# A change to a kernel

A Trainium2 kernel in raw Bass. Each change is traced through the code before it is run; then its result is given, and at the end why.

## The inputs

From the reference program:

~~~python
kernel_name = 'mk_vit_tower_d1_tok_img1024_r4_d0eb12'
~~~

The reference program's inputs, by name, type and shape:

~~~text
x: float32 [8, 3, 256, 256]
L0_tok_scharr: float32 [2, 1, 3, 3]
L0_attn_Wq: float32 [256, 256]
L0_attn_bq: float32 [256]
L0_attn_Wk: float32 [256, 256]
L0_attn_bk: float32 [256]
L0_attn_Wv: float32 [256, 256]
L0_attn_bv: float32 [256]
L0_attn_Wp: float32 [16, 16]
L0_ffn_ln_gamma: float32 [256]
L0_ffn_ln_beta: float32 [256]
L0_ffn_fc1_q: int32 [256, 1024]
L0_ffn_fc1_scales: float32 [2, 1024]
L0_ffn_fc1_bias: float32 [1024]
L0_ffn_fc2_q: int32 [1024, 256]
L0_ffn_fc2_scales: float32 [8, 256]
L0_ffn_fc2_bias: float32 [256]
~~~

## The kernel

This version passes the check below. Parts that the changes do not touch are left out, as marked.

~~~python
import concourse.bass as bass
from concourse import mybir
from contextlib import ExitStack
def vit_tower_kernel(nc, x, scharr, Wq, bq, Wk, bk, Wv, bv, Wp, ln_gamma, ln_beta,
                     fc1_q, fc1_scales, fc1_bias, fc2_q, fc2_scales, fc2_bias, out):
    fp32 = mybir.dt.float32
    fp32r = mybir.dt.float32r
    i32 = mybir.dt.int32
    ALU = mybir.AluOpType
    ACT = mybir.ActivationFunctionType
    AX = mybir.AxisListType
    P = 128
    B, C, N, E = x.shape
    NT = N // P
    KE = E // P
    D = Wp.shape[0]
    HEADS = E // D
    HPT = P // D
    F = fc1_q.shape[1]
    FT = F // P
    PAIRS = B // 2
    COLS = 2 * N
    EPS = 1e-5
    GRAY = (0.2989, 0.587, 0.114)
    Q_SCALE = float(D) ** -0.5
    SPLIT = 3 * D
    MROW = 96
    KSTACK = MROW + 2
    VW = D + 1
    OROWS = 32
    KB = 1024
    base = (nc.sbuf_base + 63) // 64 * 64
    def at(name, kb, shape, dt):
        size = 4
        for n in shape[1:]:
            size *= n
        assert base + int(kb * KB) + size <= nc.sbuf_usable_end, name
        return nc.alloc_sbuf_tensor_at(name, shape, dt, offset=base + int(kb * KB))
    hid = at("hid", 0, [P, PAIRS, NT, 2, E], fp32)
    ident = at("ident", 16, [P, P], fp32)
    stats = at("stats", 16.5, [P, 4, 6], fp32)
    mv = at("mv", 16.625, [P, 4, 2], fp32)
    rstd = at("rstd", 16.75, [P, 4], fp32)
    mhalf = at("mhalf", 16.8125, [P, 4], fp32)
    vareps = at("vareps", 16.875, [P, 4], fp32)
# ... lines 46 to 68 left out
    xr = at("xr", 25, [P, 2, C, NT, E], fp32)
    gray = at("gray", 37, [P, 2, NT, E], fp32)
    gray_h = at("gray_h", 41, [P, NT, 2, E + 2], fp32r)
# ... lines 72 to 81 left out
    xn = at("xn", 66, [P, NT, 2, E], fp32)
# ... lines 83 to 89 left out
    vals = at("vals", 100, [P, 4, NT, HEADS * VW + 16], fp32)
# ... lines 91 to 94 left out
    qs = at("qs", 133.25, [P, 2, HEADS, N], fp32r)
# ... lines 96 to 98 left out
    masks = at("masks", 117.25, [P, 3, P], fp32)
    band = at("band", 119, [P, 2, 3, P], fp32)
# ... lines 101 to 117 left out
    qk_dram = nc.dram_tensor("qk_parts", [PAIRS, 2, 2, E, COLS], fp32).ap()
    ctx = ExitStack()
    with ctx:
        def bank(name):
            return ctx.enter_context(nc.psum_tensor(name, [P, COLS], fp32))
        def sem(name):
            return ctx.enter_context(nc.semaphore(name))
# ... lines 125 to 140 left out
        s_zero = sem("zeroed")
        s_zeros = sem("zeros_ready")
        s_border = sem("gray_borders_zeroed")
        s_ones = sem("stacks_preset")
# ... lines 145 to 151 left out
        s_dv = sem("vector_chain")
        s_pl = sem("pool_chain")
        s_gray = sem("gray_split")
        s_grayp = sem("gray_ready")
        s_grayh = sem("gray_high_ready")
        s_edges = sem("edges_added")
        s_mv = sem("moments_ready")
        s_rstd = sem("rstd_ready")
        s_xn = sem("xn_ready")
# ... lines 161 to 190 left out
        turns = []
        def tok_turns(p):
            turns.extend(("tok", p, i) for i in range(2 * NT))
        def xt_turns(p):
            turns.extend(("xt", p, i) for i in range(KE))
        def qkv_turns(p):
            turns.extend(("qkv", p, i) for i in range(6))
        QKV = [(0, 0), (1, 0), None, (0, 1), (1, 1), None]
        tok_turns(0)
        xt_turns(0)
        qkv_turns(0)
        tok_turns(1)
        AT_AV_LAST, AT_NEG1, AT_OUT, AT_NEG0 = 1, 2, (3, 4), 9
        AT_XT, AT_QKV = (5, 6), (8, 9, 11, 12, 13, 14)
        AT_TOK = (5, 7, 10, 12)
        AT_AV = (5, 9, 13)
        AT_B1, AT_N3, AT_FC1 = 12, 6, (9, 11, 13)
        AT_NORM = (5, 8, 10, 13)
        def has_xt(s):
            return s % 2 == 1 and (s + 1) // 2 < PAIRS
        def has_tok(s):
            return s % 2 == 0 and s >= 2 and s // 2 + 1 < PAIRS
        for s in range(B + 2):
            for i in range(HEADS):
# ... lines 215 to 221 left out
                    turns.append(("qkv", (s + 1) // 2, AT_QKV.index(i)))
                if has_tok(s) and i in AT_TOK:
                    turns.append(("tok", s // 2 + 1, AT_TOK.index(i)))
                if i == AT_NEG0 and s < B:
                    turns.append(("neg", s, 0))
                if s == B - 1 and i == AT_B1:
                    turns.append(("b1", 0, 0))
# ... lines 229 to 234 left out
        def misc(key):
            return mi[turn[key] % 2]
        def wait_filled(eng, key):
            n = turn[key]
            eng.wait_ge(s_fill[n % 2], n // 2 + 1)
        def wait_freed(eng, key):
            n = turn[key]
            if n >= 2:
                eng.wait_ge(s_free[n % 2], n // 2)
        def wait_read(eng, key):
            n = turn[key]
            eng.wait_ge(s_free[n % 2], n // 2 + 1)
        def filled(key):
            return s_fill[turn[key] % 2]
        def freed(key):
            return s_free[turn[key] % 2]
        block = ctx.enter_context(nc.Block())
        @block.sync
        def _(eng):
            def load_x(b):
                if b >= 2:
                    eng.wait_ge(s_grayp, b - 1)
                eng.dma_start(xr[:, b % 2], x[b].rearrange("c (t p) w -> p c t w", p=P)).then_inc(s_x[b % 2], 16)
            def store_qk(p, i):
                n = 4 * p + i
                op, m = (i % 2, i // 2)
                wait_read(eng, ("qkv", p, i + i // 2))
                for part, src in enumerate((qk_h, qk_l)):
                    eng.dma_start(qk_dram[p, op, part, m * P:(m + 1) * P, :], src[:, n % 2, :].bitcast(fp32)).then_inc(s_store[n % 2], 16)
            def load_qk(b, half):
                p = b // 2
# ... lines 266 to 269 left out
                else:
                    eng.wait_ge(s_ones, 4)
                cols = slice((b % 2) * N, (b % 2 + 1) * N)
                for dst, op, parts in ((qs, 0, (0, 1, 0)), (ks, 1, (0, 0, 1))):
# ... lines 274 to 277 left out
            def pass_neg(b, half):
                u = 2 * b + half
                wait_read(eng, ("neg", b, half))
                if b >= 2:
                    eng.wait_ge(s_p2, HEADS * (b - 2) + 8 * (half + 1))
                for part in range(2):
                    eng.dma_start(qs[MROW + part:MROW + part + 1, b % 2, half * HPT:(half + 1) * HPT, :].bitcast(fp32),
                                  negrow[part * HPT:(part + 1) * HPT, u % 2, :].bitcast(fp32)).then_inc(s_nld[half], 16)
            def load_ffn(layer, part):
                q, sc, tiles = ((fc1_q, fc1_scales, KE), (fc2_q, fc2_scales, FT))[layer]
                lo, hi = (part % 2) * tiles // 2, (part % 2 + 1) * tiles // 2
                n = KE * F // tiles
                if part < 2:
                    dst, src = wraw, q.rearrange("(k p) n -> p k n", p=P)[:, lo:hi]
                    eng.dma_start(dst[:, lo * n:hi * n].rearrange("p (k n) -> p k n", k=hi - lo), src).then_inc(s_wraw, 16)
                else:
                    src = sc[lo:hi].rearrange("(a g) n -> a (g n)", a=1).broadcast_to([P, (hi - lo) * n])
                    eng.dma_start(wscale[:, lo * n:hi * n], src).then_inc(s_wraw, 16)
            eng.dma_start(s_all[:], scharr.rearrange("k o a b -> o (k a b)").broadcast_to([P, 18])).then_inc(s_scharr, 16)
            load_x(0)
# ... lines 298 to 301 left out
            for i, src in enumerate((bq, bk)):
                eng.dma_start(qk_bcol[:, i, :], src.rearrange("(m p) -> p m", p=P), allow_slow_non_contiguous=True).then_inc(s_wpd, 16)
            eng.dma_start(wv_src[:], Wv.rearrange("(k p) n -> p k n", p=P)).then_inc(s_wld, 16)
            for t in range(NT):
# ... lines 306 to 308 left out
            for dst, src in ((gamma, ln_gamma), (beta, ln_beta), (b1col, fc1_bias)):
                eng.dma_start(dst[:], src.rearrange("(m p) -> p m", p=P), allow_slow_non_contiguous=True).then_inc(s_small, 16)
            for j in range(4):
                eng.dma_start(b2[:, j, :], fc2_bias.rearrange("(a n) -> a n", a=1).broadcast_to([P, E])).then_inc(s_small, 16)
# ... lines 313 to 320 left out
            for s in range(B + 1):
# ... lines 322 to 347 left out
                if s == 4:
                    wait_filled(eng, ("tok", PAIRS - 1, 2 * NT - 1))
                    load_ffn(0, 0)
                if s == 7:
                    load_ffn(1, 2)
                    load_ffn(1, 3)
            for p in range(PAIRS):
                for h in range(2):
                    u = 2 * p + h
                    eng.wait_ge(s_osb, u + 1)
                    for b in range(2):
                        dst = out[2 * p + b, h * P:(h + 1) * P, :]
                        eng.dma_start(dst, osb[:, u % 2, b * E:(b + 1) * E]).then_inc(s_out[u % 2], 16)
            for r in range(2):
                eng.wait_ge(s_out[r], 32 * PAIRS)
        @block.gpsimd
        def _(eng):
            chain = [0]
            def link(ins):
                chain[0] += 1
                ins.then_inc(s_pl, 1)
                eng.wait_ge(s_pl, chain[0])
            eng.memset(ident[:], 0.0).then_inc(s_zero, 1)
            eng.wait_ge(s_zero, 1)
            eng.affine_select(out=ident[:], in_=ident[:], compare_op=ALU.not_equal, fill=1.0,
                              base=0, pattern=[[-1, P]], channel_multiplier=1).then_inc(s_ident, 1)
# ... lines 374 to 386 left out
            for q in (0, 32, 64):
                for c in range(C):
                    rows = halo_m[q:q + 32]
                    link(eng.affine_select(out=rows, in_=rows, compare_op=ALU.not_equal, fill=GRAY[c],
                                           base=-6 * c, pattern=[[-3, NT], [-1, 3]], channel_multiplier=1))
            eng.memset(halo[96:128].bitcast(fp32), 0.0).then_inc(s_zero, 1)
            eng.wait_ge(s_zero, 2)
            eng.wait_ge(s_wpd, 48)
            diag = wp_diag[:].rearrange("p (h e) -> p h e", e=D)
# ... lines 396 to 398 left out
                              base=D - 1, pattern=[[D, HPT], [0, D]], channel_multiplier=-1).then_inc(s_diag, 1)
            eng.wait_ge(s_diag, 1)
            eng.memset(mhalf[:], -0.5).then_inc(s_zero, 1)
            eng.memset(vals[:], 1.0).then_inc(s_zero, 1)
            for b in range(2):
                eng.memset(qs[:, b].bitcast(fp32), 0.0).then_inc(s_ones, 1)
            def rstd_of(mv_t, ve, dst, ready, n, done):
                eng.wait_ge(ready, n)
                link(eng.tensor_scalar(ve[:], mv_t[:, :, 1], EPS, 1.0, ALU.add, ALU.mult))
                eng.tensor_tensor(dst[:], ve[:], mhalf[:], ALU.pow).then_inc(done, 1)
            def gray_image(b):
                p = b // 2
                eng.wait_ge(s_x[b % 2], 16 * (b // 2 + 1))
                g = gray[:, b % 2]
                if b >= 2:
                    eng.wait_ge(s_gray, b - 1)
                ch = [xr[:, b % 2, c] for c in range(C)]
                link(eng.tensor_scalar(g, ch[0], GRAY[0], 0.0, ALU.mult, ALU.add))
                for c in range(1, C):
                    link(eng.tensor_scalar(ch[c], ch[c], GRAY[c], 0.0, ALU.mult, ALU.add))
                    ins = eng.tensor_tensor(g, g, ch[c], ALU.add)
                    if c < C - 1:
                        link(ins)
                ins.then_inc(s_grayp, 1)
                eng.wait_ge(s_grayp, b + 1)
                if p >= 1:
                    wait_filled(eng, ("tok", p - 1, 2 * NT - 1))
                eng.tensor_scalar(gray_h[:, :, b % 2, 1:E + 1], g, 1.0, 0.0, ALU.mult, ALU.add).then_inc(s_grayh, 1)
            def add_attention(b):
                for t in range(NT):
                    u = NT * b + t
                    wait_read(eng, ("out", b, t))
                    h = hid[:, b // 2, t, b % 2, :]
                    eng.tensor_tensor(h, h, att[:, u % 2, :], ALU.add).then_inc(s_h2, 1)
            rstd_of(mv, vareps, rstd, s_mv, 1, s_rstd)
            gray_image(2)
            gray_image(3)
            rstd_of(mv, vareps, rstd, s_mv, 2, s_rstd)
            for s in range(1, B + 2):
                if s == B:
                    eng.wait_ge(s_wraw, 128)
                    eng.wait_ge(s_w1r, 2)
                    wait_filled(eng, ("b1", 0, 0))
                    link(eng.tensor_scalar(wfull[:], wraw[:], -128.0, 0.5, ALU.add, ALU.mult))
                    eng.tensor_tensor(wfull[:], wfull[:], wscale[:], ALU.mult).then_inc(s_w1f, 1)
                if s >= 2:
                    add_attention(s - 2)
# ... lines 446 to 450 left out
                    gray_image(s + 3)
                    gray_image(s + 4)
                if s in (2, 4):
                    rstd_of(mv, vareps, rstd, s_mv, s // 2 + 2, s_rstd)
                if s == 6:
                    eng.wait_ge(s_wraw, 64)
                    link(eng.tensor_scalar(wfull[:], wraw[:], -128.0, 1.0, ALU.add, ALU.mult))
                    eng.tensor_tensor(wfull[:], wfull[:], wscale[:], ALU.mult).then_inc(s_w1f, 1)
            eng.wait_ge(s_small, 16 * 7)
            link(eng.tensor_scalar(b2[:], b2[:], 0.5, 0.0, ALU.mult, ALU.add))
            for p in range(PAIRS):
# ... lines 462 to 465 left out
                link(eng.tensor_tensor(r, hid[:, p].rearrange("p t b e -> p (t b e)"), xp[p % 2][:].rearrange("p t b e -> p (t b e)"), ALU.add))
                eng.tensor_tensor(r, r, b2[:].rearrange("p j e -> p (j e)"), ALU.add).then_inc(s_res, 1)
                if p + 2 < PAIRS:
                    rstd_of(mv, vareps, rstd, s_mv2, p + 3, s_rs2)
                    rstd_of(mv3, vareps3, rstd3, s_mv3, p + 3, s_rs3)
        @block.vector
        def _(eng):
            chain = [0]
            def link(ins):
                chain[0] += 1
                ins.then_inc(s_dv, 1)
                eng.wait_ge(s_dv, chain[0])
            for g in (gray_h, gray_l):
                for c in (0, E + 1):
                    eng.memset(g[:, :, :, c:c + 1].bitcast(fp32), 0.0).then_inc(s_border, 1)
            eng.wait_ge(s_scharr, 16)
            eng.wait_ge(s_masks, 3)
            for k in range(2):
                for dx in range(3):
                    for dy in range(3):
                        w = s_all[:, 9 * k + 3 * dy + dx:9 * k + 3 * dy + dx + 1]
                        if dy == 0:
                            link(eng.tensor_scalar(band[:, k, dx], masks[:, dy], w, None, ALU.mult))
                        else:
                            link(eng.scalar_tensor_tensor(out=band[:, k, dx], in0=masks[:, dy], scalar=w,
                                                          in1=band[:, k, dx], op0=ALU.mult, op1=ALU.add))
            link(eng.tensor_scalar(band_h[:], band[:], 0.5, None, ALU.mult))
            eng.scalar_tensor_tensor(out=band_l[:].rearrange("p k d j -> p (k d j)"), in0=band[:].rearrange("p k d j -> p (k d j)"),
                                     scalar=0.5, in1=band_h[:].rearrange("p k d j -> p (k d j)").bitcast(fp32),
                                     op0=ALU.mult, op1=ALU.subtract).then_inc(s_band, 1)
            def gray_first(b):
                eng.wait_ge(s_x[b % 2], 16)
                g = gray[:, b % 2]
                link(eng.tensor_scalar(g, xr[:, b % 2, 0], GRAY[0], None, ALU.mult))
                link(eng.scalar_tensor_tensor(out=g, in0=xr[:, b % 2, 1], scalar=GRAY[1], in1=g, op0=ALU.mult, op1=ALU.add))
                eng.scalar_tensor_tensor(out=g, in0=xr[:, b % 2, 2], scalar=GRAY[2], in1=g, op0=ALU.mult, op1=ALU.add).then_inc(s_grayp, 1)
                eng.wait_ge(s_grayp, b + 1)
                eng.tensor_scalar(gray_h[:, :, b % 2, 1:E + 1], g, 1.0, None, ALU.mult).then_inc(s_grayh, 1)
            def gray_low(b):
                eng.wait_ge(s_grayh, b + 1)
                eng.tensor_tensor(gray_l[:, :, b % 2, 1:E + 1], gray[:, b % 2], gray_h[:, :, b % 2, 1:E + 1].bitcast(fp32),
                                  ALU.subtract).then_inc(s_gray, 1)
            gray_first(0)
            gray_low(0)
            gray_first(1)
            gray_low(1)
            eng.wait_ge(s_zero, 2)
            for t in range(NT):
                dy = 2 if t == 0 else 0
# ... lines 515 to 520 left out
                                          op0=ALU.mult, op1=ALU.subtract))
            eng.wait_ge(s_halo_h, 2)
            eng.tensor_tensor(halo[64:96], halo_x[:], halo[0:32].bitcast(fp32), ALU.subtract).then_inc(s_halo_w, 1)
            link(eng.memset(halo_b[:].bitcast(fp32), 0.0))
            for t in range(NT):
                edge = P - 1 if t == 0 else 0
                link(eng.tensor_copy(halo_b[:, t, :, edge], halo_wh[:, 2 * t:2 * t + 2].bitcast(fp32)))
# ... lines 528 to 534 left out
            for op in range(2):
# ... lines 536 to 540 left out
                eng.scalar_tensor_tensor(out=wqk_l[:, :, cols], in0=folded, scalar=scale, in1=wqk_h[:, :, cols].bitcast(fp32),
                                         op0=ALU.mult, op1=ALU.subtract).then_inc(s_wready, 1)
                eng.wait_ge(s_fold, 3)
                eng.tensor_scalar(qk_bias[:, op], p1[2][:, KE * op:KE * (op + 1)], scale, None, ALU.mult).then_inc(s_wready, 1)
            def edges(p, t):
                wait_read(eng, ("tok", p, 2 * t))
                wait_read(eng, ("tok", p, 2 * t + 1))
                h = hid[:, p, t].rearrange("p b e -> p (b e)")
                eng.tensor_tensor(h, h, absd[:, :], ALU.add).then_inc(s_edges, 1)
            def moments(src, st, m, done):
                for j in range(4):
                    ins = eng.bn_stats(st[:, j, :], src[:, j // 2, j % 2, :])
                link(ins)
                for j in range(4):
                    ins = eng.bn_aggr(m[:, j, :], st[:, j, :])
                ins.then_inc(done, 1)
            def tok_moments(p):
                eng.wait_ge(s_edges, NT * (p + 1))
                moments(hid[:, p], stats, mv, s_mv)
            def normalise(dst, src, m, r, done):
                for j in range(4):
                    ins = eng.tensor_scalar(dst[:, j // 2, j % 2, :], src[:, j // 2, j % 2, :], m[:, j, 0:1], r[:, j:j + 1],
                                            ALU.subtract, ALU.mult)
                ins.then_inc(done, 1)
            def tok_normalise(p):
                eng.wait_ge(s_rstd, p + 1)
                if p >= 1:
                    wait_filled(eng, ("xt", p - 1, KE - 1))
                normalise(xn, hid[:, p], mv, rstd, s_xn)
            def low_part(key, n_hi, dst, src_hi, bias=None):
                wait_filled(eng, key)
                eng.wait_ge(s_hi, n_hi)
                if bias is None:
                    ins = eng.tensor_tensor(dst, misc(key)[:, :], src_hi.bitcast(fp32), ALU.subtract)
                else:
                    ins = eng.scalar_tensor_tensor(out=dst, in0=misc(key)[:, :], scalar=bias, in1=src_hi.bitcast(fp32),
                                                   op0=ALU.add, op1=ALU.subtract)
                ins.then_inc(freed(key), 1)
            def xt_low(p, kf):
                low_part(("xt", p, kf), 6 * p + kf + 1, xt_l[:, kf], xt_h[:, kf])
            def qkv_out(p, i):
                key = ("qkv", p, i)
                if QKV[i] is None:
                    b = 2 * p + i // 3
                    wait_filled(eng, key)
                    if b >= 4:
                        eng.wait_ge(s_av, 4 * (b - 3))
                    for t in range(NT):
                        dst = vals[:, b % 4, t, 0:HEADS * VW].rearrange("p (h v) -> p h v", v=VW)[:, :, 0:D]
                        src = misc(key)[:, t * E:(t + 1) * E].rearrange("p (h d) -> p h d", d=D)
                        ins = eng.tensor_tensor(dst, src, bv2[:, t].rearrange("p (h d) -> p h d", d=D), ALU.add)
                        if t == 0:
                            link(ins)
                    ins.then_inc(freed(key), 1)
                else:
                    op, m = QKV[i]
                    n = 4 * p + op + 2 * m
                    low_part(key, 6 * p + 2 + op + 2 * m + 1, qk_l[:, n % 2], qk_h[:, n % 2], qk_bias[:, op, m:m + 1])
            def split_max(b, half):
                u = 2 * b + half
                eng.wait_ge(s_max, HEADS * b + 8 * (half + 1))
                if u >= 1:
                    wait_filled(eng, ("neg", (u - 1) // 2, (u - 1) % 2))
                src = negmax[:, :, half * 8:(half + 1) * 8]
                link(eng.tensor_copy(negsplit[:, :, 0].bitcast(fp32r), src))
                eng.tensor_tensor(negsplit[:, :, 1], src, negsplit[:, :, 0], ALU.subtract).then_inc(s_split, 1)
            def neg_rows(b, half):
                u = 2 * b + half
                key = ("neg", b, half)
                wait_filled(eng, key)
                if u >= 2:
                    eng.wait_ge(s_nld[half], 32 * b)
                eng.tensor_copy(negrow[:, u % 2], misc(key)[0:16, 0:N]).then_inc(freed(key), 1)
            def scale_out(b, t):
                u = NT * b + t
                key = ("out", b, t)
                wait_filled(eng, key)
                v = misc(key)[:, :].rearrange("p (h r) -> p h r", r=OROWS)
                if b >= 1:
                    wait_read(eng, ("out", b - 1, t))
                link(eng.reciprocal(recip[:, t], v[:, :, D]))
                if u >= 2:
                    eng.wait_ge(s_h2, u - 1)
                eng.tensor_tensor(att[:, u % 2, :].rearrange("p (h d) -> p h d", d=D), v[:, :, 0:D],
                                  recip[:, t].unsqueeze(2).broadcast_to([P, HEADS, D]), ALU.mult).then_inc(freed(key), 1)
            def ffn_norm(p, part):
                if part == 0:
# ... lines 628 to 642 left out
            def nt_low(p):
                for kf in range(KE):
                    low_part(("n3", p, kf), 6 * PAIRS + KE * p + kf + 1, nt_l[p % 2][:, kf], nt_h[p % 2][:, kf])
            def y_low(p, f):
                n = FT * p + f
                eng.wait_ge(s_silu, n + 1)
                eng.tensor_tensor(y_l[:, p % 2, f], yf[:, n % 2], y_h[:, p % 2, f].bitcast(fp32), ALU.subtract).then_inc(s_y, 1)
            def add_residual(p, h):
                u = 2 * p + h
                eng.wait_ge(s_f2, 2 * (u + 1))
                eng.wait_ge(s_res, p + 1)
                if u >= 2:
                    eng.wait_ge(s_out[u % 2], 32 * (u // 2))
                eng.tensor_tensor(osb[:, u % 2], p2[u % 2][:, :], res[:, p % 2, 2 * h:2 * h + 2].rearrange("p j e -> p (j e)"),
                                  ALU.add).then_inc(s_osb, 1)
            for t in range(NT):
                edges(0, t)
            tok_moments(0)
            tok_normalise(0)
            for kf in range(KE):
                xt_low(0, kf)
            for i in range(6):
                qkv_out(0, i)
            gray_low(2)
            gray_low(3)
            for t in range(NT):
                edges(1, t)
            for s in range(B + 2):
                if s >= 1 and s <= B:
                    split_max(s - 1, 1)
                for i in range(HEADS):
# ... lines 674 to 681 left out
                        scale_out(s - 2, AT_OUT.index(i - 1))
                    if has_xt(s):
                        p = (s + 1) // 2
                        if s == 1 and i == 0:
                            tok_moments(p)
                        if s == 1 and i == 2:
                            tok_normalise(p)
                        if i - 1 in AT_XT:
                            xt_low(p, AT_XT.index(i - 1))
                        if i - 1 in AT_QKV:
                            qkv_out(p, AT_QKV.index(i - 1))
                    if has_tok(s):
                        p = s // 2 + 1
                        if i == 1:
                            gray_low(2 * p)
                            gray_low(2 * p + 1)
                        if i == AT_TOK[1] + 1:
                            edges(p, 0)
                        if i == AT_TOK[3] + 1:
                            edges(p, 1)
                            tok_moments(p)
                        if i == 15:
                            tok_normalise(p)
                    if s < B and i == 7:
                        split_max(s, 0)
                    if s < B and i == AT_NEG0 + 1:
                        neg_rows(s, 0)
                    if s == B - 1 and i in (5, 13):
# ... lines 710 to 714 left out
                        eng.scalar_tensor_tensor(out=w1_l[:, k], in0=src, scalar=cols, in1=w1_h[:, k].bitcast(fp32),
                                                 op0=ALU.mult, op1=ALU.subtract).then_inc(s_w1r, 1)
                    if s in (B - 2, B) and i in AT_NORM:
                        ffn_norm(s // B, AT_NORM.index(i))
# ... lines 719 to 725 left out
                    if s == B - 1 and i == AT_B1 + 1:
                        key = ("b1", 0, 0)
                        wait_filled(eng, key)
                        eng.tensor_tensor(b1[:], misc(key)[:, 0:FT], b1col[:], ALU.add).then_inc(freed(key), 1)
            for p in range(PAIRS + 1):
                for f in range(FT):
# ... lines 732 to 740 left out
        def _(eng):
            eng.wait_ge(s_cleared, 1)
            for t in range(NT):
                row = P if t == 0 else P - 1
                for dx in range(3):
                    lo, hi = max(0, 1 - dx), E - max(0, dx - 1)
                    first = 3 * t + dx
                    eng.dma_start(halo_x[first:first + 6 * C - 5:6, :, lo:hi],
                                  x[:, :, row, lo + dx - 1:hi + dx - 1].rearrange("b c w -> c b w")).then_inc(s_halo, 16)
            for op in range(2):
                eng.wait_ge(s_wt, op + 1)
# ... lines 752 to 757 left out
            for b in range(2):
                eng.activation(ks[:, b], wide, ACT.Identity, bias=onecol[:]).then_inc(s_ones, 1)
            def edge(p, i):
                key = ("tok", p, i)
                t = i // 2
                wait_filled(eng, key)
                if i % 2 == 0:
                    if NT * p + t >= 1:
                        eng.wait_ge(s_edges, NT * p + t)
                    dst = absd[:]
                else:
                    dst = hid[:, p, t].rearrange("p b e -> p (b e)")
                eng.activation(dst, misc(key)[:, :], ACT.Abs).then_inc(freed(key), 1)
            def xt_high(p, kf):
                key = ("xt", p, kf)
                wait_filled(eng, key)
                if p >= 1:
                    wait_filled(eng, ("qkv", p - 1, 5))
                eng.activation(xt_h[:, kf], misc(key)[:, :], ACT.Copy).then_inc(s_hi, 1)
            def qk_high(p, i):
                if QKV[i] is None:
                    return
                op, m = QKV[i]
                n = 4 * p + op + 2 * m
                key = ("qkv", p, i)
                wait_filled(eng, key)
                if n >= 2:
                    eng.wait_ge(s_store[n % 2], 32 * (n // 2))
                eng.activation(qk_h[:, n % 2], misc(key)[:, :], ACT.Identity, bias=qk_bias[:, op, m:m + 1]).then_inc(s_hi, 1)
            def exp_head(b, i):
                n = HEADS * b + i
                eng.wait_ge(s_p2, n + 1)
                if n >= 8:
                    eng.wait_ge(s_av, (n - 8) // 4 + 1)
                eng.activation(probs[:, n % 8], p2[n % 2][:, :], ACT.Exp).then_inc(s_exp, 1)
            def copy_av(b, g):
                eng.wait_ge(s_av, 4 * b + g + 1)
                if g == 0 and b >= 1:
                    wait_filled(eng, ("out", b - 1, NT - 1))
                eng.activation(otr[:, g], av[:, 0:N], ACT.Copy).then_inc(s_ot, 1)
            def nt_high(p):
                for kf in range(KE):
                    key = ("n3", p, kf)
                    wait_filled(eng, key)
                    if p >= 2:
                        eng.wait_ge(s_f1, FT * (p - 1))
                    eng.activation(nt_h[p % 2][:, kf], misc(key)[:, :], ACT.Copy).then_inc(s_hi, 1)
# ... lines 805 to 808 left out
            eng.wait_ge(s_wready, 5)
            for i in range(6):
                qk_high(0, i)
            for i in range(2 * NT):
                edge(1, i)
            for s in range(B + 2):
                for i in range(HEADS):
# ... lines 816 to 822 left out
                        xt_high((s + 1) // 2, AT_XT.index(i))
                    if has_xt(s) and i in AT_QKV:
                        qk_high((s + 1) // 2, AT_QKV.index(i))
                    if has_tok(s) and i in AT_TOK:
                        edge(s // 2 + 1, AT_TOK.index(i))
                    if s == B and i == AT_N3:
                        nt_high(0)
            eng.activation(unused[:], onecol[:], ACT.Silu)
            wait_read(eng, ("b1", 0, 0))
            for p in range(PAIRS):
                for f in range(FT):
# ... lines 834 to 839 left out
                    if n >= 2:
                        eng.wait_ge(s_y, n - 1)
                    eng.activation(yf[:, n % 2], src, ACT.Silu, bias=b1[:, f:f + 1]).then_inc(s_silu, 1)
                    if f == 3 and p + 1 < PAIRS:
                        nt_high(p + 1)
        @block.tensor
        def _(eng):
            def product(dst, pairs, more_after=False):
                steps = [(l, r) for (lh, ll), (rh, rl) in pairs for l, r in ((lh, rh), (ll, rh), (lh, rl))]
                for i, (l, r) in enumerate(steps):
                    ins = eng.matmul(dst, l, r, start=i == 0, stop=i == len(steps) - 1 and not more_after)
                return ins
            def tok(p, i):
                t, k = i // 2, i % 2
                key = ("tok", p, i)
                wait_freed(eng, key)
                if i == 0:
                    eng.wait_ge(s_gray, 2 * (p + 1))
                dst = misc(key)[:, :].rearrange("p (b e) -> p b e", b=2)
                product(dst, [((band_h[:, k, dx], band_l[:, k, dx]),
                               (gray_h[:, t, :, dx:dx + E], gray_l[:, t, :, dx:dx + E])) for dx in range(3)], more_after=True)
                eng.matmul(dst, halo_b[:, t, k], halo[:, 2 * p:2 * p + 2, :], start=False, stop=True).then_inc(filled(key), 1)
            def xt(p, kf):
                key = ("xt", p, kf)
                wait_freed(eng, key)
                if kf == 0:
                    eng.wait_ge(s_xn, p + 1)
                for b in range(2):
                    for t in range(NT):
                        c = (NT * b + t) * P
                        ins = eng.transpose(misc(key)[:, c:c + P], xn[:, t, b, kf * P:(kf + 1) * P], ident[:])
                ins.then_inc(filled(key), 1)
            def qkv(p, i):
                key = ("qkv", p, i)
                wait_freed(eng, key)
                if i == 0:
                    for kf in range(KE):
                        wait_read(eng, ("xt", p, kf))
                if QKV[i] is None:
                    bb = i // 3
                    for t in range(NT):
                        c = (NT * bb + t) * P
                        ins = product(misc(key)[:, t * E:(t + 1) * E],
                                      [((xt_h[:, kf, c:c + P], xt_l[:, kf, c:c + P]), (wqk_h[:, kf, 2 * E:], wqk_l[:, kf, 2 * E:]))
                                       for kf in range(KE)])
                else:
                    op, m = QKV[i]
                    c = op * E + m * P
                    ins = product(misc(key)[:, :], [((wqk_h[:, kf, c:c + P], wqk_l[:, kf, c:c + P]), (xt_h[:, kf], xt_l[:, kf]))
                                                    for kf in range(KE)])
                ins.then_inc(filled(key), 1)
            def scores_by_query(b, i):
                n = HEADS * b + i
                if i % 8 == 0:
                    eng.wait_ge(s_load[b % 2][i // 8], 16 * 6 * (b // 2 + 1))
                if n >= 3:
                    eng.wait_ge(s_max, n - 2)
                t = i % 2
                for j in range(2):
                    h = i - t + j
                    ins = eng.matmul(p1[n % 3][:, j * N:(j + 1) * N], qs[0:MROW, b % 2, h, t * P:(t + 1) * P],
                                     ks[0:MROW, b % 2, h, :], start=True, stop=True)
                ins.then_inc(s_p1, 1)
            def scores_by_key(b, h):
                n = HEADS * b + h
                if h % 8 == 0:
                    eng.wait_ge(s_nld[h // 8], 32 * (b + 1))
                if n >= 2:
                    eng.wait_ge(s_exp, n - 1)
                for t in range(NT):
                    ins = eng.matmul(p2[n % 2][:, t * N:(t + 1) * N], ks[0:KSTACK, b % 2, h, t * P:(t + 1) * P],
                                     qs[0:KSTACK, b % 2, h, :], start=True, stop=True)
                ins.then_inc(s_p2, 1)
# ... lines 913 to 926 left out
            def neg(b, half):
                key = ("neg", b, half)
                wait_freed(eng, key)
                eng.wait_ge(s_split, 2 * b + half + 1)
                for t in range(NT):
                    ins = eng.transpose(misc(key)[0:16, t * P:(t + 1) * P], negsplit[:, t].rearrange("p r h -> p (r h)"), ident[:])
                ins.then_inc(filled(key), 1)
            def out_rows(b, t):
                key = ("out", b, t)
                wait_freed(eng, key)
                eng.wait_ge(s_ot, 4 * (b + 1))
                for g in range(4):
                    ins = eng.transpose(misc(key)[:, g * P:(g + 1) * P], otr[:, g, t * P:(t + 1) * P], ident[:])
                ins.then_inc(filled(key), 1)
            def n3_transposed(p):
                for kf in range(KE):
                    key = ("n3", p, kf)
                    wait_freed(eng, key)
                    eng.wait_ge(s_n3, p + 1)
                    for j in range(4):
                        ins = eng.transpose(misc(key)[:, j * P:(j + 1) * P], n3[p % 2][:, j // 2, j % 2, kf * P:(kf + 1) * P], ident[:])
                    ins.then_inc(filled(key), 1)
            def fc2(p, j):
                u = 2 * p + j // 2
                if j == 0:
                    eng.wait_ge(s_y, FT * (p + 1))
                if u >= 2 and j % 2 == 0:
                    eng.wait_ge(s_osb, u - 1)
                rows = slice(j * P, (j + 1) * P)
                product(p2[u % 2][:, (j % 2) * E:(j % 2 + 1) * E],
                        [((y_h[:, p % 2, f, rows], y_l[:, p % 2, f, rows]), (w2_h[:, f], w2_l[:, f])) for f in range(FT)])\
                    .then_inc(s_f2, 1)
            def fc1(p, f):
                n = FT * p + f
                if f == 0:
                    for k in range(KE):
                        wait_read(eng, ("n3", p, k))
                if n >= 3:
                    eng.wait_ge(s_silu, n - 2)
                product(p1[n % 3][:, :], [((w1_h[:, k, f * P:(f + 1) * P], w1_l[:, k, f * P:(f + 1) * P]), (nt_h[p % 2][:, k], nt_l[p % 2][:, k]))
                                                 for k in range(KE)]).then_inc(s_f1, 1)
# ... lines 968 to 995 left out
            eng.wait_ge(s_wready, 5)
            for i in range(6):
                qkv(0, i)
            for i in range(2 * NT):
                tok(1, i)
            for s in range(B + 2):
                for i in range(HEADS):
# ... lines 1003 to 1015 left out
                        xt((s + 1) // 2, AT_XT.index(i))
                    if has_xt(s) and i in AT_QKV:
                        qkv((s + 1) // 2, AT_QKV.index(i))
                    if has_tok(s) and i in AT_TOK:
                        tok(s // 2 + 1, AT_TOK.index(i))
                    if i == AT_NEG0 and s < B:
                        neg(s, 0)
# ... lines 1023 to 1051 left out
_INS = ['x', 'L0_tok_scharr', 'L0_attn_Wq', 'L0_attn_bq', 'L0_attn_Wk', 'L0_attn_bk', 'L0_attn_Wv', 'L0_attn_bv', 'L0_attn_Wp',
        'L0_ffn_ln_gamma', 'L0_ffn_ln_beta', 'L0_ffn_fc1_q', 'L0_ffn_fc1_scales', 'L0_ffn_fc1_bias', 'L0_ffn_fc2_q',
        'L0_ffn_fc2_scales', 'L0_ffn_fc2_bias']
def kernel(**inputs):
# ... lines 1056 to 1061 left out
    for name in _INS:
        a = _np.ascontiguousarray(inputs[name])
        arrays[f"in_{name}"] = a
        args.append(nc.dram_tensor(f"in_{name}", a.shape, _mybir.dt.from_np(a.dtype), kind="ExternalInput").ap())
    args.append(nc.dram_tensor("out_0", (8, 256, 256), _mybir.dt.float32, kind="ExternalOutput").ap())
# ... lines 1067 to 1070 left out
~~~

## The check

Each version is built for the chip and then run in the instruction-level simulator with its race detector on. The run must end, and the outputs must be finite and agree with the reference within bounds. A version can fail by a data race, a semaphore race, a deadlock, NaN or inf, wrong values, a read of memory that it has not written, or a refusal by the build. The simulator fills memory that was never written with NaN and refuses most reads of bytes that still belong to an earlier tile. The race detector takes semaphore waits and drains, with what follows from them, as order. Queue order serves between TensorE's matmuls and transposes, except in the row-tile case below; on another engine it does not order a compute instruction's write after an earlier compute instruction's read, whatever the distance. It also counts as data races, when nothing orders them, two engines on one PSUM bank and 32-partition quadrant, reads included; two matmuls from different row tiles of one tiling mode into one bank and quadrant; and two Pool instructions in which different Q7 cores both read or both write the same 16 partitions, the cores being counted from each operand's start partition. A wait on an engine's compute instruction covers its earlier compute instructions. Most reads of SBUF or PSUM bytes last written under another tensor's name are refused, padding included.

## Change 1, to the kernel above

~~~diff
--- before.py
+++ after.py
@@ -199,10 +199,11 @@
         tok_turns(0)
         xt_turns(0)
         qkv_turns(0)
-        tok_turns(1)
+        turns.extend([("tok", 1, 0), ("tok", 1, 1)])
         AT_AV_LAST, AT_NEG1, AT_OUT, AT_NEG0 = 1, 2, (3, 4), 9
         AT_XT, AT_QKV = (5, 6), (8, 9, 11, 12, 13, 14)
         AT_TOK = (5, 7, 10, 12)
+        AT_TOK1 = (2, 6)
         AT_AV = (5, 9, 13)
         AT_B1, AT_N3, AT_FC1 = 12, 6, (9, 11, 13)
         AT_NORM = (5, 8, 10, 13)
@@ -222,6 +223,8 @@
                     turns.append(("qkv", (s + 1) // 2, AT_QKV.index(i)))
                 if has_tok(s) and i in AT_TOK:
                     turns.append(("tok", s // 2 + 1, AT_TOK.index(i)))
+                if s == 0 and i in AT_TOK1:
+                    turns.append(("tok", 1, 2 + AT_TOK1.index(i)))
                 if i == AT_NEG0 and s < B:
                     turns.append(("neg", s, 0))
                 if s == B - 1 and i == AT_B1:
@@ -399,13 +402,12 @@
                               base=D - 1, pattern=[[D, HPT], [0, D]], channel_multiplier=-1).then_inc(s_diag, 1)
             eng.wait_ge(s_diag, 1)
             eng.memset(mhalf[:], -0.5).then_inc(s_zero, 1)
-            eng.memset(vals[:], 1.0).then_inc(s_zero, 1)
-            for b in range(2):
-                eng.memset(qs[:, b].bitcast(fp32), 0.0).then_inc(s_ones, 1)
-            def rstd_of(mv_t, ve, dst, ready, n, done):
+            def rstd_of(mv_t, ve, dst, ready, n, done, js=slice(0, 4)):
                 eng.wait_ge(ready, n)
-                link(eng.tensor_scalar(ve[:], mv_t[:, :, 1], EPS, 1.0, ALU.add, ALU.mult))
-                eng.tensor_tensor(dst[:], ve[:], mhalf[:], ALU.pow).then_inc(done, 1)
+                link(eng.tensor_scalar(ve[:, js], mv_t[:, js, 1], EPS, 1.0, ALU.add, ALU.mult))
+                eng.tensor_tensor(dst[:, js], ve[:, js], mhalf[:, js], ALU.pow).then_inc(done, 1)
+            def tok_rstd(p, t):
+                rstd_of(mv, vareps, rstd, s_mv, NT * p + t + 1, s_rstd, slice(2 * t, 2 * t + 2))
             def gray_image(b):
                 p = b // 2
                 eng.wait_ge(s_x[b % 2], 16 * (b // 2 + 1))
@@ -430,10 +432,16 @@
                     wait_read(eng, ("out", b, t))
                     h = hid[:, b // 2, t, b % 2, :]
                     eng.tensor_tensor(h, h, att[:, u % 2, :], ALU.add).then_inc(s_h2, 1)
-            rstd_of(mv, vareps, rstd, s_mv, 1, s_rstd)
+            gray_image(1)
+            eng.memset(vals[:], 1.0).then_inc(s_zero, 1)
+            for t in range(NT):
+                tok_rstd(0, t)
             gray_image(2)
             gray_image(3)
-            rstd_of(mv, vareps, rstd, s_mv, 2, s_rstd)
+            for b in range(2):
+                eng.memset(qs[:, b].bitcast(fp32), 0.0).then_inc(s_ones, 1)
+            for t in range(NT):
+                tok_rstd(1, t)
             for s in range(1, B + 2):
                 if s == B:
                     eng.wait_ge(s_wraw, 128)
@@ -451,7 +459,8 @@
                     gray_image(s + 3)
                     gray_image(s + 4)
                 if s in (2, 4):
-                    rstd_of(mv, vareps, rstd, s_mv, s // 2 + 2, s_rstd)
+                    for t in range(NT):
+                        tok_rstd(s // 2 + 1, t)
                 if s == 6:
                     eng.wait_ge(s_wraw, 64)
                     link(eng.tensor_scalar(wfull[:], wraw[:], -128.0, 1.0, ALU.add, ALU.mult))
@@ -480,15 +489,16 @@
                     eng.memset(g[:, :, :, c:c + 1].bitcast(fp32), 0.0).then_inc(s_border, 1)
             eng.wait_ge(s_scharr, 16)
             eng.wait_ge(s_masks, 3)
-            for k in range(2):
-                for dx in range(3):
-                    for dy in range(3):
+            for dy in range(3):
+                for k in range(2):
+                    for dx in range(3):
                         w = s_all[:, 9 * k + 3 * dy + dx:9 * k + 3 * dy + dx + 1]
                         if dy == 0:
-                            link(eng.tensor_scalar(band[:, k, dx], masks[:, dy], w, None, ALU.mult))
+                            ins = eng.tensor_scalar(band[:, k, dx], masks[:, dy], w, None, ALU.mult)
                         else:
-                            link(eng.scalar_tensor_tensor(out=band[:, k, dx], in0=masks[:, dy], scalar=w,
-                                                          in1=band[:, k, dx], op0=ALU.mult, op1=ALU.add))
+                            ins = eng.scalar_tensor_tensor(out=band[:, k, dx], in0=masks[:, dy], scalar=w,
+                                                           in1=band[:, k, dx], op0=ALU.mult, op1=ALU.add)
+                link(ins)
             link(eng.tensor_scalar(band_h[:], band[:], 0.5, None, ALU.mult))
             eng.scalar_tensor_tensor(out=band_l[:].rearrange("p k d j -> p (k d j)"), in0=band[:].rearrange("p k d j -> p (k d j)"),
                                      scalar=0.5, in1=band_h[:].rearrange("p k d j -> p (k d j)").bitcast(fp32),
@@ -507,8 +517,6 @@
                                   ALU.subtract).then_inc(s_gray, 1)
             gray_first(0)
             gray_low(0)
-            gray_first(1)
-            gray_low(1)
             eng.wait_ge(s_zero, 2)
             for t in range(NT):
                 dy = 2 if t == 0 else 0
@@ -521,6 +529,7 @@
                                           op0=ALU.mult, op1=ALU.subtract))
             eng.wait_ge(s_halo_h, 2)
             eng.tensor_tensor(halo[64:96], halo_x[:], halo[0:32].bitcast(fp32), ALU.subtract).then_inc(s_halo_w, 1)
+            gray_low(1)
             link(eng.memset(halo_b[:].bitcast(fp32), 0.0))
             for t in range(NT):
                 edge = P - 1 if t == 0 else 0
@@ -547,26 +556,26 @@
                 wait_read(eng, ("tok", p, 2 * t + 1))
                 h = hid[:, p, t].rearrange("p b e -> p (b e)")
                 eng.tensor_tensor(h, h, absd[:, :], ALU.add).then_inc(s_edges, 1)
-            def moments(src, st, m, done):
-                for j in range(4):
+            def moments(src, st, m, done, js=range(4)):
+                for j in js:
                     ins = eng.bn_stats(st[:, j, :], src[:, j // 2, j % 2, :])
                 link(ins)
-                for j in range(4):
+                for j in js:
                     ins = eng.bn_aggr(m[:, j, :], st[:, j, :])
                 ins.then_inc(done, 1)
-            def tok_moments(p):
-                eng.wait_ge(s_edges, NT * (p + 1))
-                moments(hid[:, p], stats, mv, s_mv)
-            def normalise(dst, src, m, r, done):
-                for j in range(4):
+            def tok_moments(p, t):
+                eng.wait_ge(s_edges, NT * p + t + 1)
+                moments(hid[:, p], stats, mv, s_mv, (2 * t, 2 * t + 1))
+            def normalise(dst, src, m, r, done, js=range(4)):
+                for j in js:
                     ins = eng.tensor_scalar(dst[:, j // 2, j % 2, :], src[:, j // 2, j % 2, :], m[:, j, 0:1], r[:, j:j + 1],
                                             ALU.subtract, ALU.mult)
                 ins.then_inc(done, 1)
-            def tok_normalise(p):
-                eng.wait_ge(s_rstd, p + 1)
-                if p >= 1:
+            def tok_normalise(p, t):
+                eng.wait_ge(s_rstd, NT * p + t + 1)
+                if p >= 1 and t == 0:
                     wait_filled(eng, ("xt", p - 1, KE - 1))
-                normalise(xn, hid[:, p], mv, rstd, s_xn)
+                normalise(xn, hid[:, p], mv, rstd, s_xn, (2 * t, 2 * t + 1))
             def low_part(key, n_hi, dst, src_hi, bias=None):
                 wait_filled(eng, key)
                 eng.wait_ge(s_hi, n_hi)
@@ -657,16 +666,15 @@
                                   ALU.add).then_inc(s_osb, 1)
             for t in range(NT):
                 edges(0, t)
-            tok_moments(0)
-            tok_normalise(0)
+                tok_moments(0, t)
+                tok_normalise(0, t)
             for kf in range(KE):
                 xt_low(0, kf)
             for i in range(6):
                 qkv_out(0, i)
-            gray_low(2)
-            gray_low(3)
-            for t in range(NT):
-                edges(1, t)
+                if i in (1, 3):
+                    gray_low(2 + i // 2)
+            edges(1, 0)
             for s in range(B + 2):
                 if s >= 1 and s <= B:
                     split_max(s - 1, 1)
@@ -682,14 +690,16 @@
                         scale_out(s - 2, AT_OUT.index(i - 1))
                     if has_xt(s):
                         p = (s + 1) // 2
-                        if s == 1 and i == 0:
-                            tok_moments(p)
-                        if s == 1 and i == 2:
-                            tok_normalise(p)
+                        if s == 1 and i < NT:
+                            tok_moments(p, i)
+                        if s == 1 and NT <= i < 2 * NT:
+                            tok_normalise(p, i - NT)
                         if i - 1 in AT_XT:
                             xt_low(p, AT_XT.index(i - 1))
                         if i - 1 in AT_QKV:
                             qkv_out(p, AT_QKV.index(i - 1))
+                    if s == 0 and i == AT_TOK1[1] + 1:
+                        edges(1, 1)
                     if has_tok(s):
                         p = s // 2 + 1
                         if i == 1:
@@ -699,9 +709,11 @@
                             edges(p, 0)
                         if i == AT_TOK[3] + 1:
                             edges(p, 1)
-                            tok_moments(p)
+                            for t in range(NT):
+                                tok_moments(p, t)
                         if i == 15:
-                            tok_normalise(p)
+                            for t in range(NT):
+                                tok_normalise(p, t)
                     if s < B and i == 7:
                         split_max(s, 0)
                     if s < B and i == AT_NEG0 + 1:
@@ -809,7 +821,7 @@
             eng.wait_ge(s_wready, 5)
             for i in range(6):
                 qk_high(0, i)
-            for i in range(2 * NT):
+            for i in range(2):
                 edge(1, i)
             for s in range(B + 2):
                 for i in range(HEADS):
@@ -823,6 +835,8 @@
                         xt_high((s + 1) // 2, AT_XT.index(i))
                     if has_xt(s) and i in AT_QKV:
                         qk_high((s + 1) // 2, AT_QKV.index(i))
+                    if s == 0 and i in AT_TOK1:
+                        edge(1, 2 + AT_TOK1.index(i))
                     if has_tok(s) and i in AT_TOK:
                         edge(s // 2 + 1, AT_TOK.index(i))
                     if s == B and i == AT_N3:
@@ -863,7 +877,7 @@
                 key = ("xt", p, kf)
                 wait_freed(eng, key)
                 if kf == 0:
-                    eng.wait_ge(s_xn, p + 1)
+                    eng.wait_ge(s_xn, NT * (p + 1))
                 for b in range(2):
                     for t in range(NT):
                         c = (NT * b + t) * P
@@ -996,7 +1010,7 @@
             eng.wait_ge(s_wready, 5)
             for i in range(6):
                 qkv(0, i)
-            for i in range(2 * NT):
+            for i in range(2):
                 tok(1, i)
             for s in range(B + 2):
                 for i in range(HEADS):
@@ -1016,6 +1030,8 @@
                         xt((s + 1) // 2, AT_XT.index(i))
                     if has_xt(s) and i in AT_QKV:
                         qkv((s + 1) // 2, AT_QKV.index(i))
+                    if s == 0 and i in AT_TOK1:
+                        tok(1, 2 + AT_TOK1.index(i))
                     if has_tok(s) and i in AT_TOK:
                         tok(s // 2 + 1, AT_TOK.index(i))
                     if i == AT_NEG0 and s < B:
~~~

### Trace

Step 1. The hunks in order.
- Turns: `tok_turns(1)` becomes `("tok",1,0)` and `("tok",1,1)`. `("tok",1,2)` and `("tok",1,3)` join s=0 at i=2 and i=6. This touches the misc banks and `s_fill`/`s_free`.
- Pool, first hunk: the `vals` and `qs` memsets move (`s_zero`, `s_ones`). `rstd_of` gains `js`, and `tok_rstd` waits on `s_mv` per t.
- Pool, second hunk: `gray_image(1)` is new, followed by `vals`, two `tok_rstd`, images 2 and 3, `qs`, and `tok_rstd(1,t)`. In the s loop, `tok_rstd` is called per t.
- Vector: the `band` loop is reordered to one `link` per dy. `gray_first(1)` is removed and `gray_low(1)` is placed after the `halo[64:96]` write.
- Vector: moments and normalise are split per t (`stats`, `mv`, `rstd`, `xn`, `s_mv`, `s_rstd`, `s_xn`). `gray_low(2)` and `gray_low(3)` are interleaved with `qkv_out`, and `edges(1,1)` moves to s=0, i=7.
- ScalarE and TensorE: `edge`/`tok` (1,2) and (1,3) move to the same s=0 slots. `xt` waits for `s_xn` at `NT * (p + 1)`.

Step 2, the turns. With NT=2 the prologue holds tok(1,0) and tok(1,1) on TensorE, and `for i in range(2)` matches on ScalarE. At s=0, i=2 and i=6, TensorE, ScalarE and the turn list all test `s == 0 and i in AT_TOK1`, so the numbering agrees where printed. In each, the new test stands before the neg slot at i=9. ScalarE `edge(1,2)` waits `s_edges >= 3`, which `edges(1,0)` supplies in the Vector prologue. `edges(1,1)` at i=7 needs `edge(1,3)`, issued at i=6. No cycle shows in the printed lines.

Step 3, the band loop. Does the dy=1 write read an unfinished dy=0 result? Each dy round issues six instructions on disjoint `band[:, k, dx]`, then `link(ins)` waits on the sixth, which covers the five before it. That closes it.

Step 4, the split moments. `tok_moments(0,0)` raises `s_mv` to 1 and `tok_rstd(0,0)` waits for NT*0+0+1=1. The next pair uses 2, then 3 and 4 for p=1. For p=3, t=1 the wait is 8, after eight increments. `s_rstd` follows the same count, and `xt(p)` waits for 2, 4, 6, 8 on `s_xn`.

Could Pool's `rstd[0:2]` for p=1 overwrite values that normalise(0,0) still reads? It waits `s_mv >= 3`, raised by a Vector compute instruction after that normalise, and a wait on a compute instruction covers earlier compute instructions of the engine. The slices `ve[:, js]` and `mv_t[:, js, 1]` are SBUF operands of two columns, legal on Pool.

Step 5, the moved memsets. Vector waits `s_zero >= 2`; the increments are ident, halo, mhalf and vals, in Pool order, and Pool waits for the first two itself. `mhalf` still precedes every pow. `vals` is set before `tok_rstd(0,0)`, and Vector writes `vals` only after `tok_normalise(0,1)`, which waits on a later Pool increment.

`qs` now follows `gray_image(3)`, while load_qk waits `s_ones >= 4`. `gray_image(3)` needs load_x(3). Where sync issues load_x(2) and load_x(3) relative to the first load_qk is left out (lines 298 to 347), so a cycle there is not decided.

Step 6, the new `gray_image(1)`. Its lines for b=1 are: `eng.wait_ge(s_x[b % 2], 16 * (b // 2 + 1))`, that is s_x[1] >= 16; no `s_gray` wait because b < 2; then the chain on `xr[:, 1]` and `gray[:, 1]`; then `ins.then_inc(s_grayp, 1)` and `eng.wait_ge(s_grayp, 2)`; then the `gray_h` write with `then_inc(s_grayh, 1)`. The buffers are image 1's own, distinct from image 0's.

Question: who else raises `s_grayp` at this time? Vector's `gray_first(0)` ends with `then_inc(s_grayp, 1)`, then `eng.wait_ge(s_grayp, b + 1)`, that is >= 1, and then reads `g` for `gray_h`. That wait is meant for Vector's own increment. Does anything hold Pool's increment until Vector's wait has passed?

Pool's printed waits before it are `s_zero`, `s_wpd >= 48`, `s_diag`, its own `s_pl` and s_x[1]. Load_x(1) has no `s_grayp` wait, and the wpd loads shown are plain loads. None follows from `gray_first(0)`. In the other direction, Vector has waited for `s_masks`, which bounds Vector and not Pool.

So Pool's increment may bring `s_grayp` to 1 while Vector's third gray instruction is still running. Vector's wait is then met by the wrong increment.

Step 7, consequences. With the wait met by Pool, the `gray_h` read of `gray[:, 0]` follows its writer only by queue order. The Trainium skill's VectorE page says the drain does not make a same-engine read after write safe without a semaphore. Stale values and an unordered pair are possible.

The version before had both first increments on Vector, in order, and Pool's first one (image 2) came after `s_mv >= 1`, itself behind all Vector's gray work. `rstd_of(mv, vareps, rstd, s_mv, 1, s_rstd)` was the gate; `gray_image(1)` now stands ahead of any `s_mv` wait.

Step 8, other waits of the same kind. `load_x(2)` has `eng.wait_ge(s_grayp, b - 1)`, that is >= 1, to protect `xr[:, 0]` from being overwritten. Pool's image 1 can meet it while Vector still reads `xr[:, 0]`.

`gray_low(0)` waits `s_grayh >= 1`. Pool's `gray_h` for image 1 follows `s_grayp >= 2`, which covers Vector's `gray[:, 0]` writer but not Vector's later `gray_h` write, so that wait can also be met by the wrong engine. `gray_low(1)` waits for 2, which needs both increments, and is sound.

Step 9, the later images. `gray_image(2)` follows `tok_rstd(0,1)`, so `s_mv >= 2` puts it behind `gray_low(1)`. Its increments to 3 can meet no wait still pending at 1 or 2 on Vector. `gray_low(2)` after `qkv_out(0,1)` waits `s_grayh >= 3`. Pool reaches this without waiting on that Vector position, so no loop shows there.

Step 10, weighing. The firm finding is `s_grayp` (and `s_grayh`) raised by Pool and Vector with no order between, against waits at 1 in `gray_first(0)`, `load_x(2)` and `gray_low(0)`. This is structural: it does not depend on which engine is faster in the run. Unseen Pool lines 374 to 386 could in principle hold a wait on Vector, but nothing printed suggests one. The data races on `gray` and `xr` are consequences of the same fault and rank behind it. A hang around `s_ones` stays undecided. The forecast is a semaphore race.

Verdict before the run: it fails with a semaphore race (chance of passing: 6 in 100).

### Result

The version failed with a semaphore race.

~~~text
SemaphoreRace: Pool (I-533) increments semaphore 127:gray_ready from 1 to 2 and is not ordered after SP (I-146)'s wait for it >= 1, which can be met by DVE (I-787) (incremented it to 1) and also by this update: on hardware the wait may pass after either.
~~~

## Trying a fix

Steps 6 and 8 found it: Pool (I-533) raises `gray_ready` from 1 to 2 unordered with SP (I-146)'s wait for 1 in `load_x(2)`, meant for DVE (I-787). Waiting for `s_grayh >= 1` before Pool's last add also orders Pool's `s_grayh` increment, and keeps the earlier overlap.

~~~diff
--- before.py
+++ after.py
@@ -419,4 +419,6 @@
                 for c in range(1, C):
                     link(eng.tensor_scalar(ch[c], ch[c], GRAY[c], 0.0, ALU.mult, ALU.add))
+                    if b == 1 and c == C - 1:
+                        eng.wait_ge(s_grayh, 1)
                     ins = eng.tensor_tensor(g, g, ch[c], ALU.add)
                     if c < C - 1:
~~~

Vector raises `s_grayh` to 1 only after its own `s_grayp` increment and wait, so both of Pool's increments for image 1 now follow the increments that every wait at 1 counts. The new wait needs only `gray_first(0)`, whose printed inputs come earlier, so it should close no cycle. Still open are the left-out positions of `load_x(3)` and the first `load_qk`, where a hang could have stayed hidden; a pass is the likelier outcome. Chance of passing: 84 in 100.

The patched version passed the check.

The pass confirms that one wait is enough for `s_grayp` and `s_grayh`, and that the order around `s_ones` does not hang; the patched version was not run on a chip. It cures the fault. Pool's last add for image 1 can no longer overlap `gray_first(0)`; its earlier steps can. Where `s_masks`, which `gray_first(0)` needs first, is raised is left out, so the forecast's "earlier" was partly a guess.

## Why change 1 failed

The deciding rule behind the message: where every increment adds 1, as here, an increment that a wait did not count is safe only if it is ordered after the wait or after the increments that the wait counted.

Before the change, images 0 and 1 were both on Vector, in order. Pool's first increment, for image 2, needed `s_x[0] >= 32`, which `load_x(2)` supplies after its wait, and `s_mv >= 1`, which Vector raises after its own gray increments. By the rule either one is enough for the wait in `load_x(2)`.

By the code a chip could be harmed: if Pool finishes first, the DMA for image 2 may overwrite `xr[:, 0]` while Vector reads it. Not run.

The trace in hindsight. Right cause. Step 6 decided it, and step 8 named the reported wait in `load_x(2)`.

Step 2 is false in "In each, the new test stands before the neg slot": the printed ScalarE code has no neg slot there; its test precedes `if s == B and i == AT_N3`. Step 7 is false in "itself behind all Vector's gray work": `gray_low(2)` and `gray_low(3)` came later; only images 0 and 1 were finished.

The second fault, `gray_low(0)` met through `s_grayh`, is gone in the patched version too, because Pool's increment of that semaphore now follows Vector's. Step 5's doubt about `s_ones` rested on left-out lines; the patched version keeps that order, so it closes under the check.

To carry over. When one step of a counted sequence moves to another engine, check for every wait on the shared counter at a value below the moved increment's that the increment is ordered after it, or after the increments that it counts, waits on third engines such as the DMA issuer included.
